# A change to a kernel

A Trainium2 kernel in raw Bass. Each change is traced through the code before it is run; then its result is given, and at the end why.

## The inputs

From the reference program:

~~~python
kernel_name = 'mk_conv_seq_d1_conv_nchw512_1da565'
_drawn_inputs = setup_inputs
def setup_inputs(seed: int = 0):
    np.random.seed(seed)
    _w = jnp.asarray
    def _rec_inputs():
        import jax
        import jax.numpy as jnp
        _gk = jax.random.key(seed)
        x = 7.22e-05 + 1 * jax.random.normal(jax.random.fold_in(_gk, 1), (16, 512, 32, 32), jnp.float32)
        return x
    x = _rec_inputs()
    def _L0_conv_setup():
        import jax, jax.numpy as jnp
        import numpy as np
        NUM_HEADS = 8
        NUM_GROUPS = 32
        EPS = 1e-05
        def group_norm(x, w, b):
            B, C, H, W = x.shape
            xg = x.reshape(B, NUM_GROUPS, -1)
            mean = xg.mean(axis=-1, keepdims=True)
            var = xg.var(axis=-1, keepdims=True)
            xg = (xg - mean) * jax.lax.rsqrt(var + EPS)
            return xg.reshape(B, C, H, W) * w[None, :, None, None] + b[None, :, None, None]
        key = jax.random.key(seed)
        ks = jax.random.split(key, 3)
        B, C, H, W = (16, 512, 32, 32)
        x = jax.random.normal(ks[0], (B, C, H, W), dtype=jnp.float32)
        norm_w = jnp.ones((C,), jnp.float32)
        norm_b = jnp.zeros((C,), jnp.float32)
        qkv_w = jax.random.normal(ks[1], (3 * C, C), dtype=jnp.float32) * C ** (-0.5)
        qkv_b = jnp.zeros((3 * C,), jnp.float32)
        proj_w = jax.random.normal(ks[2], (C, C), dtype=jnp.float32) * C ** (-0.5)
        proj_b = jnp.zeros((C,), jnp.float32)
        return {'x': x, 'norm_w': norm_w, 'norm_b': norm_b, 'qkv_w': qkv_w, 'qkv_b': qkv_b, 'proj_w': proj_w, 'proj_b': proj_b}
    _L0_conv_all = _L0_conv_setup()
    _L0_conv_in = {k: v for k, v in _L0_conv_all.items() if k in ('norm_w', 'norm_b', 'qkv_w', 'qkv_b', 'proj_w', 'proj_b', )}
    del _L0_conv_all
    return {
        "x": x,
        "L0_conv_norm_w": _L0_conv_in["norm_w"],
        "L0_conv_norm_b": _L0_conv_in["norm_b"],
        "L0_conv_qkv_w": _L0_conv_in["qkv_w"],
        "L0_conv_qkv_b": _L0_conv_in["qkv_b"],
        "L0_conv_proj_w": _L0_conv_in["proj_w"],
        "L0_conv_proj_b": _L0_conv_in["proj_b"],
    }
def setup_inputs(seed=0):
    import zlib
    import numpy as np
    out = dict(_drawn_inputs(seed))
    spreads = {'L0_conv_norm_w': (1.0, 0.2),
     'L0_conv_norm_b': (0.0, 0.1),
     'L0_conv_qkv_b': (0.0, 0.1),
     'L0_conv_proj_b': (0.0, 0.1)}
    factors = {}
    for name, (base, spread) in spreads.items():
        noise = np.random.default_rng([zlib.crc32(name.encode()), seed]).standard_normal(out[name].shape)
        drawn = base * np.exp(spread * noise) if base else spread * noise
        out[name] = jnp.asarray(drawn.astype(out[name].dtype))
    for name, factor in factors.items():
        out[name] = (out[name] * factor).astype(out[name].dtype)
    return out
~~~

## The kernel

This version passes the check below. Parts that the changes do not touch are left out, as marked.

~~~python
from contextlib import ExitStack
from dataclasses import dataclass
import numpy as np
import concourse.bass as bass
from concourse import mybir
ALU = mybir.AluOpType
ACT = mybir.ActivationFunctionType
AX_X = mybir.AxisListType.X
F32 = mybir.dt.float32
F16 = mybir.dt.float16
P = 128
GROUPS = 32
EPS = 1e-5
TINY = 1e-30
P_SHIFT = 6.0 * float(np.log(2.0))
STRIDE = 8
def ds(start, size):
    return bass.ds(start, size)
@dataclass(frozen=True)
class Step:
    loop: object
    k: int
    def __add__(self, n):
        return Step(self.loop, self.k + n)
    def __sub__(self, n):
        return Step(self.loop, self.k - n)
    def of_image(self):
        return Step(self.loop, self.k - self.k % 4)
    def at(self, a, b=0):
        return a * self.k + b if self.loop is None else self.loop * (STRIDE * a) + (a * self.k + b)
def build_attention_block(nc, x, norm_w, norm_b, qkv_w, qkv_b, proj_w, proj_b, ident_in, group_in, out):
    B, C, H, W = x.shape
    L = H * W
    HEADS = 8
    D = C // HEADS
    CT = C // P
    LT = L // P
    PAIRS = HEADS // 2
    T = B * PAIRS
    HALF = L // 2
    QT = HALF // P
    SLOTS = LT
    ROWS = 3 * C + C
    RT = ROWS // P
    AHEAD = CT + 2
    SCALE = float(D) ** -0.5
    assert D == 64 and HALF == 512 and CT == 4 and LT == 8 and PAIRS == CT and T % 2 == 0
    BLOCKS = 8
    ROW = 32
    K0, K1, Q0, Q1, V0, V1, O0, O1 = range(8)
    FIRST = ((0, K0), (0, K1), (0, Q0), (0, Q1), (0, V0), (0, V1), (1, K0))
    MAXES_AHEAD = 10
    x_tiles = x.rearrange("b (t p) h w -> (b t) p (h w)", p=P)
    out_tiles = out.rearrange("b (t p) h w -> (b t) p (h w)", p=P)
    value_rows = nc.dram_tensor("value_rows", [2, C], F32, kind="Internal").ap()
    neg_rows = nc.dram_tensor("neg_rows", [4, HALF], F32, kind="Internal").ap()
    inverse_sums = nc.dram_tensor("inverse_sums", [4, HALF], F32, kind="Internal").ap()
    with ExitStack() as ctx:
        def sb(name, shape, dt=F32):
            return ctx.enter_context(nc.sbuf_tensor(name, shape, dt))
        def sem(name):
            return ctx.enter_context(nc.semaphore(name))
        def sems(name):
            return [sem(f"{name}{i}") for i in range(2)]
        w_hi = sb("w_hi", [P, CT, ROWS], F16)
        w_lo = sb("w_lo", [P, CT, ROWS], F16)
# ... lines 67 to 69 left out
        o_lo = sb("o_lo", [P, 2 * PAIRS, L], F16)
        x_norm = sb("x_norm", [P, L])
        x_res = [sb(f"x_res{i}", [P, HALF]) for i in range(2)]
        y_tile = [sb(f"y_tile{i}", [P, HALF]) for i in range(2)]
# ... lines 74 to 77 left out
        k_lo = [sb(f"k_lo{i}", [P, L], F16) for i in range(2)]
        v = [sb(f"v{i}", [P, LT, P]) for i in range(2)]
        shift = [sb(f"shift{i}", [P, 2, HALF]) for i in range(2)]
        prob_all = sb("prob_all", [P, SLOTS, 2, HALF])
# ... lines 82 to 118 left out
        def w_row(t):
            return row_homes[t // 8][:, (t % 8) * C : (t % 8 + 1) * C]
        def w_rows(t):
            return row_homes[t // 8][:, (t % 8) * C : (t % 8 + 4) * C].rearrange("p (t c) -> p t c", c=C)
        def x_home(m):
            home = (o_hi, o_lo)[m // CT][:, 2 * (m % CT) : 2 * (m % CT) + 2, :]
            return home.rearrange("p a l -> p (a l)").bitcast(F32)
        rows = key_sums_all[:, 0:2].rearrange("p i h l -> p (i h l)").rearrange("p (r c) -> p r c", r=4)
        NORM_W, NORM_B, V_BIAS, V_SCALE = range(4)
        score = [ctx.enter_context(nc.psum_tensor(f"score{i}", [P, 2, HALF], F32)) for i in range(2)]
        maxes = ctx.enter_context(nc.psum_tensor("maxes", [P, 2, HALF], F32))
        pv = ctx.enter_context(nc.psum_tensor("pv", [P, HALF], F32))
        side = ctx.enter_context(nc.psum_tensor("side", [P, HALF], F32))
# ... lines 132 to 149 left out
        s_gvar = sem("s_gvar")
        s_vareps = sem("s_vareps")
# ... lines 152 to 158 left out
        s_qklo = sem("s_qklo")
# ... lines 160 to 182 left out
        s_omul = sem("s_omul")
        s_ohi = sem("s_ohi")
        s_olo = sem("s_olo")
        s_passed = {name: sem(f"s_passed_{name}") for name in ("sp", "act", "dve")}
        block = ctx.enter_context(nc.Block())
        def steps(eng, pair, flush):
            def one(t, before=True, qkv=True, ahead=True, norm=True, proj=True):
                pair(t, t.k % 2, before=before, qkv=qkv, ahead=ahead, norm=norm, proj=proj)
            for k in range(PAIRS + 1):
                one(Step(None, k), before=k > 0, proj=k >= PAIRS)
            rounds = (T - AHEAD - PAIRS - 1) // STRIDE
            with eng.Fori(0, rounds) as i:
                for k in range(STRIDE):
                    one(Step(i, PAIRS + 1 + k))
            for k in range(PAIRS + 1 + rounds * STRIDE, T):
                one(Step(None, k), qkv=k < T - 1, ahead=k < T - 2, norm=k < T - AHEAD)
            flush()
        def side_groups(t):
            k = t.k if t.loop is None else PAIRS
            qkv = t.loop is not None or k < T - 1
            ahead = t.loop is not None or k < T - 2
            proj = k >= PAIRS
            return [(t + 1, K1) if qkv else None, (t + 1, V0) if qkv else None,
                    (t + 1, Q0) if qkv else None, (t + 1, V1) if qkv else None,
                    (t + 1, Q1) if qkv else None, (t - PAIRS, O0) if proj else None,
                    (t + 2, K0) if ahead else None, (t - PAIRS, O1) if proj else None]
        def side_before_has_output(t):
            return t.loop is not None or t.k - 1 >= PAIRS
        def side_before(t, b):
            groups = (side_groups(t - 1) if t.loop is not None or t.k > 0 else [(Step(None, 1), K0)]) + side_groups(t)[:b]
            return [g for g in groups if g][-1]
        def side_number(t, b):
            if t.loop is not None:
                return t.at(8, len(FIRST) - 2 * PAIRS + b)
            return len(FIRST) + sum(g is not None for k in range(t.k) for g in side_groups(Step(None, k))) + sum(
                g is not None for g in side_groups(t)[:b])
        ALL_USES = len(FIRST) + 6 * T - 7 + 2 * (T - PAIRS)
        @block.sync
        def _(sp):
            def wait_passed(semaphore, value):
                sp.wait_ge(semaphore, value)
                sp.sem_inc(s_passed["sp"], 1)
            sp.dma_start(rows[:, NORM_W, :], norm_w.rearrange("(a c) -> a c", a=1).to_broadcast([P, C])).then_inc(s_setup_in, 16)
            sp.dma_start(rows[:, NORM_B, :], norm_b.rearrange("(a c) -> a c", a=1).to_broadcast([P, C])).then_inc(s_setup_in, 16)
            with nc.allow_non_contiguous_dma(reason="biases, once"):
                sp.dma_start(bias_in[:, 0 : RT - CT], qkv_b.rearrange("(t p) -> p t", p=P)).then_inc(s_setup_in, 16)
                sp.dma_start(bias_in[:, RT - CT : RT], proj_b.rearrange("(t p) -> p t", p=P)).then_inc(s_setup_in, 16)
            sp.dma_start(ident[:], ident_in).then_inc(s_setup_in, 16)
            sp.dma_start(group_mean[:], group_in).then_inc(s_setup_in, 16)
            for m in range(AHEAD):
                sp.dma_start(x_home(m), x_tiles[m, :, :]).then_inc(s_xn, 16)
            qkv_rows = qkv_w.rearrange("(t p) c -> p t c", p=P)
            for part in (2, 0, 1):
                sp.dma_start(w_rows(CT * part), qkv_rows[:, CT * part : CT * (part + 1), :]).then_inc(s_w_in[part], 16)
            sp.dma_start(w_rows(3 * CT), proj_w.rearrange("(t p) c -> p t c", p=P)).then_inc(s_w_in[3], 16)
            sp.wait_ge(s_vscale, 1)
            with nc.allow_non_contiguous_dma(reason="scales and biases, once"):
                sp.dma_start(value_rows[0, :].rearrange("(t p) -> p t", p=P), row_scale[:, 2 * CT : 3 * CT]).then_inc(s_vscale_out, 16)
                sp.dma_start(value_rows[1, :].rearrange("(t p) -> p t", p=P), bias[:, 2 * CT : 3 * CT]).then_inc(s_vscale_out, 16)
# ... lines 242 to 244 left out
            def load_x(m):
                sp.dma_start(x_norm[:], x_tiles[ds(m.at(1), 1), :, :].rearrange("a p l -> p (a l)")).then_inc(s_xn, 16)
            def spread_maxima(t, qh):
                wait_passed(s_mboth, t.at(2, qh + 1))
                rows_of = neg_rows[2 * qh : 2 * qh + 2, :]
                sp.dma_start(rows_of.rearrange("h (p j) -> p h j", j=QT), neg_both[qh][:]).then_inc(s_mdram[qh], 16)
                wait_passed(s_mdram[qh], t.at(16, 32))
                for h in range(2):
                    sp.dma_start(shift[qh][:, h, :], neg_rows[2 * qh + h : 2 * qh + h + 1, :].to_broadcast([P, HALF])).then_inc(s_shift[qh], 16)
            def sum_columns(t):
                wait_passed(s_zrow, t.at(1, 1))
                for row in range(4):
                    sp.dma_start(z_cols[:, row, :], z_rows[ROW * row : ROW * row + 1, :]).then_inc(s_zcols, 16)
            def denominators(t):
                wait_passed(s_zinv, t.at(1, 1))
                wait_passed(s_denom, t.at(64, 64))
                sp.dma_start(inverse_sums.rearrange("h (p j) -> p h j", j=QT), z_inv[:]).then_inc(s_zdram, 16)
                wait_passed(s_omul, t.at(2, 2))
                wait_passed(s_zdram, t.at(16, 32))
                for row in range(4):
                    qh, h = divmod(row, 2)
                    sp.dma_start(denom[qh][D * h : D * h + D, :], inverse_sums[row : row + 1, :].to_broadcast([D, HALF])).then_inc(s_denom, 16)
            def load_residual(o):
                wait_passed(s_y, o.at(2, 2))
                for qh in range(2):
                    sp.dma_start(x_res[qh][:], x_tiles[ds(o.at(1), 1), :, qh * HALF : (qh + 1) * HALF].rearrange("a p l -> p (a l)")).then_inc(s_res[qh], 16)
            def store(o, qh):
                wait_passed(s_y, o.at(2, 2 + qh + 1))
                sp.dma_start(out_tiles[ds(o.at(1), 1), :, qh * HALF : (qh + 1) * HALF].rearrange("a p l -> p (a l)"), y_tile[qh][:]).then_inc(s_out[qh], 16)
            spread_maxima(Step(None, 0), 0)
            def pair(t, par, before, qkv, ahead, norm, proj):
                if norm:
                    wait_passed(s_hlo, t.at(1, AHEAD))
                    load_x(t + AHEAD)
                if side_before_has_output(t):
                    store(t - 1 - PAIRS, 1)
                if before:
                    sum_columns(t - 1)
                if before:
                    denominators(t - 1)
                spread_maxima(t, 1)
                if proj:
                    load_residual(t - PAIRS)
                if qkv:
                    spread_maxima(t + 1, 0)
                if proj:
                    store(t - PAIRS, 0)
            def flush():
                last = Step(None, T - 1)
                sum_columns(last)
                store(last - PAIRS, 1)
                denominators(last)
                for k in range(T - PAIRS, T):
                    load_residual(Step(None, k))
                    for qh in range(2):
                        store(Step(None, k), qh)
# ... lines 301 to 304 left out
        def _(pe):
            pe.wait_ge(s_setup_in, 16 * 6)
            def group_product(m, n=1):
                pe.wait_ge(s_stats, m.at(1, n))
                pe.matmul(side[:, 0:n], group_mean[:], mean_var[:, 0:n, 0], start=True, stop=True).then_inc(s_gmean, n)
            def group_spread(m, n=1):
                pe.wait_ge(s_spread, m.at(1, n))
                pe.matmul(side[:, 8 : 8 + n], group_mean[:], spread[:, 0:n], start=True, stop=True).then_inc(s_gvar, n)
            group_product(Step(None, 0), AHEAD)
            group_spread(Step(None, 0), AHEAD)
            pe.wait_ge(s_vareps, AHEAD)
            for t in range(RT):
# ... lines 317 to 323 left out
            def projection_products(w0, rhs_hi, rhs_lo, slot, half, bank):
                cols = slice(half * HALF, (half + 1) * HALF)
                for c in range(CT):
                    r_hi, r_lo = (r[:, slot + c, cols] for r in (rhs_hi, rhs_lo))
                    pe.matmul(bank, w_hi[:, c, w0 : w0 + P], r_hi, start=(c == 0), stop=False)
                    pe.matmul(bank, w_hi[:, c, w0 : w0 + P], r_lo, start=False, stop=False)
                    mm = pe.matmul(bank, w_lo[:, c, w0 : w0 + P], r_hi, start=False, stop=(c == CT - 1))
                return mm
            def value_products(of, slot, vh, bank):
                for lt in range(4 * vh, 4 * vh + 4):
                    dst = bank[:, (lt % 4) * P : (lt % 4 + 1) * P]
                    for c in range(CT):
                        hh, hl = (h[:, slot + c, lt * P : (lt + 1) * P] for h in (h_hi, h_lo))
                        wh, wl = (w[:, c, 2 * C + P * of : 2 * C + P * (of + 1)] for w in (w_hi, w_lo))
                        pe.matmul(dst, hh, wh, start=(c == 0), stop=False)
                        pe.matmul(dst, hh, wl, start=False, stop=False)
                        mm = pe.matmul(dst, hl, wh, start=False, stop=(c == CT - 1))
                return mm
            def side_read(target, group):
                if group in (V0, V1):
                    pe.wait_ge(s_vnew, target.at(2, group - V0 + 1))
                elif group in (O0, O1):
                    pe.wait_ge(s_yproj, target.at(2, group - O0 + 1))
                else:
                    pe.wait_ge(s_qklo, target.at(4, group + 1))
            def side_product(target, group, bank=side[:]):
                slot = CT * (target.k // CT % 2)
                of = target.k % CT
                if group in (V0, V1):
                    mm = value_products(of, slot, group - V0, bank)
                elif group in (O0, O1):
                    mm = projection_products(3 * C + P * of, o_hi, o_lo, slot, group - O0, bank)
                elif group in (K0, K1):
                    mm = projection_products(C + P * of, h_hi, h_lo, slot, group - K0, bank)
                else:
                    mm = projection_products(P * of, h_hi, h_lo, slot, group - Q0, bank)
                mm.then_inc(s_side_full, 1)
            def max_tile(n, par, qh, i, bank=maxes, banks=1):
                j, kh = divmod(i, 2)
                if not (isinstance(n, int) and n < banks):
                    pe.wait_ge(s_maxed, n + 1 - banks)
                for h in range(2):
                    r = slice(D * h, D * h + D)
                    mm = pe.matmul(bank[:, h, :], q_hi[par][r, qh * HALF + j : (qh + 1) * HALF : QT],
                                   k_hi[par][r, kh * HALF : (kh + 1) * HALF], start=True, stop=True)
                mm.then_inc(s_max, 1)
            def scores(t, par, u):
                qh, kt = divmod(u, LT)
                if u == 0:
                    pe.wait_ge(s_qklo, t.at(4, 4))
                pe.wait_ge(s_sub, t.at(2 * LT, u + 1))
                cols = slice(qh * HALF, (qh + 1) * HALF)
                keys = slice(kt * P, (kt + 1) * P)
                half_rows = (slice(0, D), slice(D, P))
                for h, r in enumerate(half_rows):
                    pe.matmul(score[u % 2][:, h, :], k_hi[par][r, keys], q_hi[par][r, cols], start=True, stop=False)
                for h, r in enumerate(half_rows):
                    pe.matmul(score[u % 2][:, h, :], k_hi[par][r, keys], q_lo[par][r, cols], start=False, stop=False)
                for h, r in enumerate(half_rows):
                    mm = pe.matmul(score[u % 2][:, h, :], k_lo[par][r, keys], q_hi[par][r, cols], start=False, stop=True)
                mm.then_inc(s_full, 1)
            def values(t, par, u):
                qh, kt = divmod(u, LT)
                if u == 0:
                    pe.wait_ge(s_vnew, t.at(2, 2))
                if u == 0 and (t.loop is not None or t.k > 0):
                    pe.wait_ge(s_zrow, t.at(1))
                if kt == 0:
                    pe.wait_ge(s_oraw, t.at(2, qh + 1))
                pe.wait_ge(s_exp, t.at(2 * LT, u + 3))
                for h in range(2):
                    mm = pe.matmul(pv[D * h : D * h + D, :], v[par][:, kt, D * h : D * h + D], prob[u % SLOTS][:, h, :],
                                   start=(kt == 0), stop=(kt == LT - 1))
                mm.then_inc(s_pv, 1)
            def key_totals(t, par):
                pe.wait_ge(s_oraw, t.at(2, 3))
                pe.wait_ge(s_pool, t.at(14, 21))
                for row in range(4):
                    qh, h = divmod(row, 2)
                    mm = pe.matmul(pv[ROW * row : ROW * row + ROW, :], ones[:], key_sums[par][qh][:, h, :], start=True, stop=True)
                mm.then_inc(s_z, 1)
            pe.wait_ge(s_hlo, CT)
            for use, (target, group) in enumerate(FIRST):
                if use >= 2:
                    side_read(Step(None, FIRST[use - 2][0]), FIRST[use - 2][1])
                side_product(Step(None, target), group, turns[use % 2])
            pe.wait_ge(s_qkhi, 4)
            for n in range(MAXES_AHEAD):
                max_tile(n, 0, n // 8, n % 8, max_banks[n % 3], 3)
            def pair(t, par, before, qkv, ahead, norm, proj):
                for b in range(BLOCKS):
                    u = 2 * b
                    n = t.at(2 * LT, MAXES_AHEAD + 2 * b)
                    measured = b < 3 or qkv
                    step = 2 + 2 * b
                    if step < 8:
                        of_max = (par, 1, step)
                    elif step < 16:
                        of_max = (1 - par, 0, step - 8)
                    else:
                        of_max = (1 - par, 1, step - 16)
                    if measured:
                        if b == 3:
                            pe.wait_ge(s_qkhi, t.at(4, 4 + 3))
                        if b == 7:
                            pe.wait_ge(s_qkhi, t.at(4, 4 + 4))
                        max_tile(n, of_max[0], of_max[1], of_max[2])
                    scores(t, par, u)
                    scores(t, par, u + 1)
                    grouped = norm and b in (2, 4)
                    if grouped or side_groups(t)[b]:
                        side_read(*side_before(t, b))
                    if grouped and b == 2:
                        group_product(t + AHEAD)
                    if grouped and b == 4:
                        group_spread(t + AHEAD)
                    if b > 0:
                        values(t, par, u - 2)
                        values(t, par, u - 1)
                    elif before:
                        values(t - 1, 1 - par, 2 * LT - 2)
                        values(t - 1, 1 - par, 2 * LT - 1)
                    if measured:
                        max_tile(n + 1, of_max[0], of_max[1], of_max[2] + 1)
                    if side_groups(t)[b]:
                        target, group = side_groups(t)[b]
                        if group in (K1, K0):
                            pe.wait_ge(s_hlo, target.of_image().at(1, CT))
                        if group == O0:
                            pe.wait_ge(s_olo, t.of_image().at(2, 2))
                        if grouped and b == 2:
                            pe.wait_ge(s_spread, (t + AHEAD).at(1, 1))
                        if grouped and b == 4:
                            pe.wait_ge(s_vareps, (t + AHEAD).at(1, 1))
                        side_product(target, group)
                    if b == 0 and before:
                        key_totals(t - 1, 1 - par)
            def flush():
                last = Step(None, T - 1)
                for u in range(2 * LT - 2, 2 * LT):
                    values(last, 1, u)
                key_totals(last, 1)
                pe.wait_ge(s_zrow, T)
                pe.wait_ge(s_olo, 2 + 2 * T)
                side_read(Step(None, T - 1 - PAIRS), O1)
                for c in range(CT):
                    for group in (O0, O1):
                        if c > 0:
                            side_read(Step(None, T - PAIRS + c - 1), group)
                        side_product(Step(None, T - PAIRS + c), group, turns[group % 2])
            steps(pe, pair, flush)
        @block.scalar
        def _(act):
            act.sem_inc(s_exp, 2)
            act.sem_inc(s_oraw, 1)
            def normed_high(m, x_tile):
                act.wait_ge(s_xnorm, m.at(1, 1))
                act.sem_inc(s_passed["act"], 1)
                act.activation(h_hi[:, m.k % (2 * CT), :], x_tile, ACT.Copy).then_inc(s_hhi, 1)
            for m in range(AHEAD):
                normed_high(Step(None, m), x_home(m))
            for t in range(RT):
                act.wait_ge(s_wt, t + 1)
                act.activation(w_hi[:, :, t * P : (t + 1) * P], score[t % 2][:, 0, :].rearrange("p (c r) -> p c r", c=CT),
                               ACT.Copy).then_inc(s_whi, 1)
            def side_out(use, target, group, bank=side[:]):
                par = target.k % 2
                act.wait_ge(s_side_full, use + 1)
                if group in (V0, V1):
                    vh = group - V0
                    act.activation(v[par][:, 4 * vh : 4 * vh + 4, :].rearrange("p t d -> p (t d)"), bank, ACT.Copy).then_inc(s_vnew, 1)
                    return
                cols = slice((group % 2) * HALF, (group % 2 + 1) * HALF)
                column = (0 if group >= Q0 else PAIRS) + target.k % CT
                if group in (K0, K1):
                    act.activation(k_hi[par][:, cols], bank, ACT.Identity, bias=qk_bias[:, column : column + 1]).then_inc(s_qkhi, 1)
                    return
                act.activation(q_hi[par][:, cols], bank, ACT.Identity, bias=qk_bias[:, column : column + 1],
                               scale=qk_scale[:, column : column + 1]).then_inc(s_qkhi, 1)
                act.wait_ge(s_qkhi, target.at(4, group + 1))
                act.wait_ge(s_qklo, target.at(4, group))
                act.activation(q_rest[:], q_hi[par][:, cols], ACT.Identity, bias=qk_bias[:, column : column + 1],
                               scale=-1.0).then_inc(s_qrest, 1)
            def projected(use, o, qh, bank=side[:]):
                r = 3 * CT + o.k % CT
                act.wait_ge(s_side_full, use + 1)
                act.wait_ge(s_out[qh], o.at(16, 16))
                act.activation(y_tile[qh][:], bank, ACT.Identity, bias=bias[:, r : r + 1], scale=row_scale[:, r : r + 1]).then_inc(s_yproj, 1)
            def exponentials(t, u):
                act.wait_ge(s_sub, t.at(2 * LT, u + 3))
                act.activation(prob[u % SLOTS], prob[u % SLOTS], ACT.Exp, bias=exp_bias[:, 0:1], scale=SCALE).then_inc(s_exp, 1)
            def spreads(m):
                act.wait_ge(s_gmean, m.at(1, 1))
                act.activation(neg_mean[:], side[:, 0:1], ACT.Copy, scale=-1.0).then_inc(s_dve, 1)
                act.activation(dev[:, 0:1], side[:, 0:1], ACT.Identity, bias=mean_var[:, 0, 0:1], scale=-1.0).then_inc(s_dve, 2)
                act.wait_ge(s_dve, m.at(3, 3))
                act.activation(spread[:, 0:1], dev[:, 0:1], ACT.Identity, bias=mean_var[:, 0, 1:2], scale=dev[:, 0:1]).then_inc(s_spread, 1)
            def variance(m):
                act.wait_ge(s_gvar, m.at(1, 1))
                act.activation(var_eps[:, 0:1], side[:, 8:9], ACT.Identity, bias=eps[:, 0:1]).then_inc(s_vareps, 1)
            def normalise(m, x_tile):
                act.wait_ge(s_rstd, m.at(1, 1))
                act.activation(norm_bias[:], neg_mean[:], ACT.Copy, scale=rstd[:, 0:1]).then_inc(s_nbias, 1)
                act.wait_ge(s_nbias, m.at(1, 1 - AHEAD))
                act.activation(x_tile, x_tile, ACT.Identity, bias=norm_bias[:, 0:1], scale=rstd[:, 0:1]).then_inc(s_xnorm, 1)
            def output(t, qh):
                act.wait_ge(s_pv, t.at(2 * LT, SLOTS + LT * (qh + 1)))
                if t.loop is not None or t.k > 0:
                    act.wait_ge(s_olo, t.at(2, qh - 1))
                act.activation(o_raw[t.k % 2][qh][:], pv[:], ACT.Copy).then_inc(s_oraw, 1)
            def total_rows(t):
                act.wait_ge(s_z, t.at(1, 3))
                act.wait_ge(s_zcols, t.at(64, 64))
                act.activation(z_rows[:], pv[:], ACT.Copy).then_inc(s_zrow, 1)
            def output_high(t, qh):
                act.wait_ge(s_omul, t.at(2, qh + 3))
                act.activation(o_hi[:, t.k % (2 * PAIRS), qh * HALF : (qh + 1) * HALF], o_raw[t.k % 2][qh][:], ACT.Copy).then_inc(s_ohi, 1)
            for use, (target, group) in enumerate(FIRST):
                side_out(use, Step(None, target), group, turns[use % 2])
            def pair(t, par, before, qkv, ahead, norm, proj):
                for b in range(BLOCKS):
                    if b == 1 and before:
                        total_rows(t - 1)
                    if norm and b == 2:
                        spreads(t + AHEAD)
                    if norm and b == 4:
                        variance(t + AHEAD)
                    if norm and b == 6:
                        normalise(t + AHEAD, x_norm[:])
                        normed_high(t + AHEAD, x_norm[:])
                    exponentials(t, 2 * b)
                    if b == 0 and before:
                        output(t - 1, 1)
                    if b == 4:
                        output(t, 0)
                    exponentials(t, 2 * b + 1)
                    if b == 3 and before:
                        output_high(t - 1, 0)
                        output_high(t - 1, 1)
                    if side_groups(t)[b]:
                        target, group = side_groups(t)[b]
                        if group >= O0:
                            projected(side_number(t, b), target, group - O0)
                        else:
                            side_out(side_number(t, b), target, group)
            def flush():
                last = Step(None, T - 1)
                output(last, 1)
                total_rows(last)
                for qh in range(2):
                    output_high(last, qh)
                for k in range(T - PAIRS, T):
                    for qh in range(2):
                        projected(ALL_USES + 2 * (k - T + PAIRS) + qh, Step(None, k), qh, turns[qh])
            steps(act, pair, flush)
        @block.vector
        def _(dve):
            chain = [0]
            def link(ins):
                chain[0] += 1
                ins.then_inc(s_setup_v, 1)
                dve.wait_ge(s_setup_v, chain[0])
            dve.sem_inc(s_y, 2)
            link(dve.memset(ones[:], 1.0))
            link(dve.memset(exp_bias[:], P_SHIFT))
            link(dve.memset(minus_half[:], -0.5))
            link(dve.memset(eps[:], EPS))
            for i in range(2):
                dve.sem_inc(s_mdram[i], 16)
            dve.sem_inc(s_sub, 2)
            dve.wait_ge(s_setup_in, 16 * 6)
            def statistics(m, x_tiles_in):
                n = len(x_tiles_in)
                dve.wait_ge(s_xn, m.at(16, 16 * n))
                for i, x_tile in enumerate(x_tiles_in):
                    for half in range(2):
                        dve.bn_stats(stats[:, i, half, :], x_tile[:, half * HALF : (half + 1) * HALF]).then_inc(s_bn, 1)
                dve.wait_ge(s_bn, m.at(2, 2 * n))
                dve.sem_inc(s_passed["dve"], 1)
                for i in range(n):
                    dve.bn_aggr(mean_var[:, i, :], stats[:, i, :, :].rearrange("p a s -> p (a s)")).then_inc(s_stats, 1)
            def first_spreads(n):
                dve.wait_ge(s_gmean, n)
                dve.tensor_copy(g_mean[:, 0:n], side[:, 0:n]).then_inc(s_dve, n)
                dve.wait_ge(s_dve, n)
                dve.tensor_tensor(dev[:, 0:n], mean_var[:, 0:n, 0], g_mean[:, 0:n], ALU.subtract).then_inc(s_dve, n)
                dve.wait_ge(s_dve, 2 * n)
                dve.tensor_tensor(dev2[:, 0:n], dev[:, 0:n], dev[:, 0:n], ALU.mult).then_inc(s_dve, n)
                dve.wait_ge(s_dve, 3 * n)
                dve.tensor_tensor(spread[:, 0:n], dev2[:, 0:n], mean_var[:, 0:n, 1], ALU.add).then_inc(s_spread, n)
            def first_variance(n):
                dve.wait_ge(s_gvar, n)
                dve.tensor_scalar(var_eps[:, 0:n], side[:, 8 : 8 + n], EPS, None, ALU.add).then_inc(s_vareps, n)
            def normalise(i, x_tile):
                dve.wait_ge(s_rstd, AHEAD)
                dve.tensor_scalar(x_tile, x_tile, g_mean[:, i : i + 1], rstd[:, i : i + 1], ALU.subtract, ALU.mult).then_inc(s_xnorm, 1)
            fold_scratch = (denom[0][:], denom[1][:], o_raw[0][0][:], o_raw[0][1][:])
            def fold_bias(t, bias_row):
                link(dve.tensor_tensor_reduce(fold_scratch[t % 4], w_row(t), rows[:, bias_row, :], 1.0, 0.0,
                                              ALU.mult, ALU.add, bias_w[:, t : t + 1]))
            def fold_scale(t, scale_row):
                scale = rows[:, scale_row : scale_row + 1, :].to_broadcast([P, 4, C])
                link(dve.tensor_tensor(w_rows(t), w_rows(t), scale, ALU.mult))
                link(dve.tensor_reduce(row_max[:, t : t + 4], w_rows(t), AX_X, ALU.max, apply_absolute_value=True))
            def fold(part):
                dve.wait_ge(s_w_in[part], 16)
                for t in range(CT * part, CT * (part + 1)):
                    fold_bias(t, NORM_B)
                fold_scale(CT * part, NORM_W)
            def scale_rows(t0, t1, with_bias):
                r = slice(t0, t1)
                link(dve.tensor_tensor(bias[:, r], bias_w[:, r], bias_in[:, r], ALU.add))
                if with_bias:
                    link(dve.tensor_scalar(bias_abs[:, r], bias[:, r], -1.0, None, ALU.mult))
                    link(dve.tensor_tensor(bias_abs[:, r], bias_abs[:, r], bias[:, r], ALU.max))
                    link(dve.tensor_tensor(row_max[:, r], row_max[:, r], bias_abs[:, r], ALU.max))
                link(dve.tensor_scalar(row_scale[:, r], row_max[:, r], TINY, None, ALU.max))
                link(dve.reciprocal(row_inv[:, r], row_scale[:, r]))
            def scaled_rows(t):
                dve.tensor_scalar(w_row(t), w_row(t), row_inv[:, t : t + 1], None, ALU.mult).then_inc(s_wrow, 1)
            def low_rows(t):
                dve.wait_ge(s_whi, t + 1)
                dve.tensor_tensor(w_lo[:, :, t * P : (t + 1) * P], score[t % 2][:, 0, :].rearrange("p (c r) -> p c r", c=CT),
                                  w_hi[:, :, t * P : (t + 1) * P], ALU.subtract).then_inc(s_wlo, 1)
# ... lines 648 to 664 left out
            for t in range(RT):
# ... lines 666 to 673 left out
                if t == 8:
                    fold_scale(3 * CT, V_SCALE)
                    scale_rows(3 * CT, RT, False)
            def side_low(target, group, bank=side[:]):
                par = target.k % 2
                cols = slice((group % 2) * HALF, (group % 2 + 1) * HALF)
                column = (0 if group >= Q0 else PAIRS) + target.k % CT
                if group in (K0, K1):
                    dve.wait_ge(s_qkhi, target.at(4, group + 1))
                    dve.scalar_tensor_tensor(k_lo[par][:, cols], bank, qk_bias[:, column : column + 1], k_hi[par][:, cols],
                                             ALU.add, ALU.subtract).then_inc(s_qklo, 1)
                else:
                    dve.wait_ge(s_qrest, target.at(2, group - Q0 + 1))
                    dve.scalar_tensor_tensor(q_lo[par][:, cols], bank, qk_scale[:, column : column + 1], q_rest[:],
                                             ALU.mult, ALU.add).then_inc(s_qklo, 1)
            def reduce_max(n, qh, i, bank=maxes):
                j, kh = divmod(i, 2)
                dve.wait_ge(s_max, n + 1)
                dve.tensor_reduce(neg_max[qh][:, :, j, kh], bank[:], AX_X, ALU.max, negate=True).then_inc(s_maxed, 1)
            def max_columns(t, qh):
                dve.wait_ge(s_maxed, t.at(16, 8 * qh + 8))
                dve.wait_ge(s_mdram[qh], t.at(16, 16))
                dve.tensor_reduce(neg_both[qh][:], neg_max[qh][:], AX_X, ALU.min).then_inc(s_mboth, 1)
            def shifted(t, u):
                qh, kt = divmod(u, LT)
                if kt == 0:
                    dve.wait_ge(s_shift[qh], t.at(32, 32))
                dve.wait_ge(s_full, t.at(2 * LT, u + 1))
                dve.wait_ge(s_pv, t.at(2 * LT, u + 1))
                dve.wait_ge(s_pool, t.at(14, 7 * qh + max(kt, 1)))
                dve.tensor_tensor(prob[u % SLOTS], score[u % 2][:], shift[qh][:], ALU.add).then_inc(s_sub, 1)
            def inverses(t):
                dve.wait_ge(s_zcols, t.at(64, 128))
                dve.wait_ge(s_zdram, t.at(16, 16))
                dve.reciprocal(z_inv[:], z_cols[:]).then_inc(s_zinv, 1)
            for use in range(4):
                side_low(Step(None, 0), FIRST[use][1], turns[use % 2])
            side_low(Step(None, 1), K0)
            for n in range(8):
                reduce_max(n, 0, n, max_banks[n % 3])
            max_columns(Step(None, 0), 0)
            for n in range(8, MAXES_AHEAD):
                reduce_max(n, 1, n - 8, max_banks[n % 3])
            def pair(t, par, before, qkv, ahead, norm, proj):
                for b in range(BLOCKS):
                    n = t.at(2 * LT, MAXES_AHEAD + 2 * b)
                    step = 2 + 2 * b
                    qh = 0 if 8 <= step < 16 else 1
                    measured = b < 3 or qkv
                    if measured:
                        reduce_max(n, qh, step % 8)
                    if b > 0 and side_groups(t)[b - 1] and side_groups(t)[b - 1][1] < V0:
                        side_low(*side_groups(t)[b - 1])
                    shifted(t, 2 * b)
                    shifted(t, 2 * b + 1)
                    if measured:
                        reduce_max(n + 1, qh, step % 8 + 1)
                    if b == 2:
                        max_columns(t, 1)
                    if b == 6 and qkv:
                        max_columns(t + 1, 0)
                    if b == 1 and before:
                        inverses(t - 1)
                    if norm and b == 0:
                        statistics(t + AHEAD, [x_norm[:]])
            def flush():
                inverses(Step(None, T - 1))
            steps(dve, pair, flush)
        @block.gpsimd
        def _(pool):
            pool.sem_inc(s_pv, SLOTS)
            pool.sem_inc(s_pool, 7)
            pool.sem_inc(s_z, 2)
            pool.sem_inc(s_omul, 2)
            pool.sem_inc(s_zcols, 64)
            pool.sem_inc(s_zdram, 16)
            pool.sem_inc(s_denom, 64)
            pool.sem_inc(s_olo, 2)
            for i in range(2):
                pool.sem_inc(s_out[i], 16)
            def inverse_spread(m, n=1):
                pool.wait_ge(s_vareps, m.at(1, n))
                pool.tensor_tensor(rstd[:, 0:n], var_eps[:, 0:n], minus_half[:, 0:n], ALU.pow).then_inc(s_rstd, n)
            def normed_low(m, x_tile):
                pool.wait_ge(s_hhi, m.at(1, 1))
                hi, lo = (h[:, m.k % (2 * CT), :] for h in (h_hi, h_lo))
                pool.tensor_tensor(lo, x_tile, hi, ALU.subtract).then_inc(s_hlo, 1)
            pool.wait_ge(s_setup_v, 3)
            inverse_spread(Step(None, 0), AHEAD)
            for m in range(AHEAD):
                normed_low(Step(None, m), x_home(m))
            def add_keys(t, u):
                qh, kt = divmod(u, LT)
                if kt == 0:
                    return
                acc = key_sums[t.k % 2][qh]
                pool.wait_ge(s_exp, t.at(2 * LT, u + 3))
                if kt == 1:
                    pool.wait_ge(s_z, t.at(1, 1))
                    pool.tensor_tensor(acc, prob[u % SLOTS - 1], prob[u % SLOTS], ALU.add).then_inc(s_pool, 1)
                else:
                    pool.wait_ge(s_pool, t.at(14, 7 * qh + 7 + kt - 1))
                    pool.tensor_tensor(acc, acc, prob[u % SLOTS], ALU.add).then_inc(s_pool, 1)
            def add_residual(o, qh):
                pool.wait_ge(s_yproj, o.at(2, qh + 1))
                pool.wait_ge(s_res[qh], o.at(16, 16))
                pool.tensor_tensor(y_tile[qh][:], y_tile[qh][:], x_res[qh][:], ALU.add).then_inc(s_y, 1)
            def divide(t, qh):
                out = o_raw[t.k % 2][qh]
                pool.wait_ge(s_denom, t.at(64, 128))
                pool.wait_ge(s_oraw, t.at(2, qh + 2))
                pool.tensor_tensor(out[:], out[:], denom[qh][:], ALU.mult).then_inc(s_omul, 1)
            def output_low(t, qh):
                pool.wait_ge(s_ohi, t.at(2, qh + 1))
                lo, hi = (o[:, t.k % (2 * PAIRS), qh * HALF : (qh + 1) * HALF] for o in (o_lo, o_hi))
                pool.tensor_tensor(lo, o_raw[t.k % 2][qh][:], hi, ALU.subtract).then_inc(s_olo, 1)
            def pair(t, par, before, qkv, ahead, norm, proj):
                for b in range(BLOCKS):
                    if norm and b == 5:
                        inverse_spread(t + AHEAD)
                    if norm and b == 6:
                        normed_low(t + AHEAD, x_norm[:])
                    if b == 0 and side_before_has_output(t):
                        add_residual(t - 1 - PAIRS, 1)
                    if b == 6 and proj:
                        add_residual(t - PAIRS, 0)
                    add_keys(t, 2 * b)
                    add_keys(t, 2 * b + 1)
                    if before:
                        for qh in range(2):
                            if b == 2:
                                divide(t - 1, qh)
                            if b == 4:
                                output_low(t - 1, qh)
            def flush():
                add_residual(Step(None, T - 1 - PAIRS), 1)
                for qh in range(2):
                    divide(Step(None, T - 1), qh)
                    output_low(Step(None, T - 1), qh)
                for k in range(T - PAIRS, T):
                    for qh in range(2):
                        add_residual(Step(None, k), qh)
            steps(pool, pair, flush)
_INS = ["x", "L0_conv_norm_w", "L0_conv_norm_b", "L0_conv_qkv_w", "L0_conv_qkv_b", "L0_conv_proj_w", "L0_conv_proj_b"]
def kernel(**inputs):
    import numpy as _np
    import concourse.bacc as _bacc
    from concourse import mybir as _mybir
    from concourse.bass_utils import run_bass_kernel_spmd as _run
    nc = _bacc.Bacc("TRN2", target_bir_lowering=False, num_devices=1)
    arrays, args = {}, []
    channels_per_group = inputs["x"].shape[1] // GROUPS
    constants = {
        "identity": _np.eye(P, dtype=_np.float32),
        "group_average": _np.kron(_np.eye(P // channels_per_group), _np.full((channels_per_group,) * 2, 1.0 / channels_per_group)).astype(_np.float32),
    }
    for name in _INS + list(constants):
        a = _np.ascontiguousarray(inputs[name] if name in inputs else constants[name])
        arrays[f"in_{name}"] = a
        args.append(nc.dram_tensor(f"in_{name}", a.shape, _mybir.dt.from_np(a.dtype), kind="ExternalInput").ap())
    y = nc.dram_tensor("out_y", inputs["x"].shape, _mybir.dt.float32, kind="ExternalOutput").ap()
    build_attention_block(nc, *args, y)
    r = _run(nc, [arrays], core_ids=[0])
    return r.results[0]["out_y"]
~~~

## The check

Each version is built for the chip and then run in the instruction-level simulator with its race detector on. The run must end, and the outputs must be finite and agree with the reference within bounds. A version can fail by a data race, a semaphore race, a deadlock, NaN or inf, wrong values, a read of memory that it has not written, or a refusal by the build. The simulator fills memory that was never written with NaN and refuses most reads of bytes that still belong to an earlier tile. The race detector takes semaphore waits and drains, with what follows from them, as order. Queue order serves between TensorE's matmuls and transposes, except in the row-tile case below; on another engine it does not order a compute instruction's write after an earlier compute instruction's read, whatever the distance. It also counts as data races, when nothing orders them, two engines on one PSUM bank and 32-partition quadrant, reads included; two matmuls from different row tiles of one tiling mode into one bank and quadrant; and two Pool instructions in which different Q7 cores both read or both write the same 16 partitions, the cores being counted from each operand's start partition. A wait on an engine's compute instruction covers its earlier compute instructions. Most reads of SBUF or PSUM bytes last written under another tensor's name are refused, padding included.

## Change 1, to the kernel above

~~~diff
--- before.py
+++ after.py
@@ -206,6 +206,8 @@
                     (t + 1, Q0) if qkv else None, (t + 1, V1) if qkv else None,
                     (t + 1, Q1) if qkv else None, (t - PAIRS, O0) if proj else None,
                     (t + 2, K0) if ahead else None, (t - PAIRS, O1) if proj else None]
+        def normed_before(t):
+            return t.loop is not None or 0 < t.k <= T - AHEAD
         def side_before_has_output(t):
             return t.loop is not None or t.k - 1 >= PAIRS
         def side_before(t, b):
@@ -422,6 +424,12 @@
                         of_max = (1 - par, 0, step - 8)
                     else:
                         of_max = (1 - par, 1, step - 16)
+                    if norm and b in (3, 5):
+                        side_read(*side_before(t, b))
+                        if b == 3:
+                            group_product(t + AHEAD)
+                        else:
+                            group_spread(t + AHEAD)
                     if measured:
                         if b == 3:
                             pe.wait_ge(s_qkhi, t.at(4, 4 + 3))
@@ -430,37 +438,34 @@
                         max_tile(n, of_max[0], of_max[1], of_max[2])
                     scores(t, par, u)
                     scores(t, par, u + 1)
-                    grouped = norm and b in (2, 4)
-                    if grouped or side_groups(t)[b]:
-                        side_read(*side_before(t, b))
-                    if grouped and b == 2:
-                        group_product(t + AHEAD)
-                    if grouped and b == 4:
-                        group_spread(t + AHEAD)
-                    if b > 0:
-                        values(t, par, u - 2)
-                        values(t, par, u - 1)
-                    elif before:
-                        values(t - 1, 1 - par, 2 * LT - 2)
-                        values(t - 1, 1 - par, 2 * LT - 1)
-                    if measured:
-                        max_tile(n + 1, of_max[0], of_max[1], of_max[2] + 1)
+                    if b % 2 == 1:
+                        if b == 1 and before:
+                            key_totals(t - 1, 1 - par)
+                        if measured:
+                            max_tile(n + 1, of_max[0], of_max[1], of_max[2] + 1)
                     if side_groups(t)[b]:
                         target, group = side_groups(t)[b]
                         if group in (K1, K0):
                             pe.wait_ge(s_hlo, target.of_image().at(1, CT))
                         if group == O0:
                             pe.wait_ge(s_olo, t.of_image().at(2, 2))
-                        if grouped and b == 2:
+                        side_read(*side_before(t, b))
+                        if norm and b == 3:
                             pe.wait_ge(s_spread, (t + AHEAD).at(1, 1))
-                        if grouped and b == 4:
+                        if norm and b in (5, 6):
                             pe.wait_ge(s_vareps, (t + AHEAD).at(1, 1))
                         side_product(target, group)
-                    if b == 0 and before:
-                        key_totals(t - 1, 1 - par)
+                    if b % 2 == 0:
+                        if measured:
+                            max_tile(n + 1, of_max[0], of_max[1], of_max[2] + 1)
+                        for back in (4, 3, 2, 1):
+                            if b > 0:
+                                values(t, par, u - back)
+                            elif before:
+                                values(t - 1, 1 - par, 2 * LT - back)
             def flush():
                 last = Step(None, T - 1)
-                for u in range(2 * LT - 2, 2 * LT):
+                for u in range(2 * LT - 4, 2 * LT):
                     values(last, 1, u)
                 key_totals(last, 1)
                 pe.wait_ge(s_zrow, T)
@@ -540,32 +545,37 @@
                 act.activation(o_hi[:, t.k % (2 * PAIRS), qh * HALF : (qh + 1) * HALF], o_raw[t.k % 2][qh][:], ACT.Copy).then_inc(s_ohi, 1)
             for use, (target, group) in enumerate(FIRST):
                 side_out(use, Step(None, target), group, turns[use % 2])
+            def side_evacuated(t, b):
+                if side_groups(t)[b]:
+                    target, group = side_groups(t)[b]
+                    if group >= O0:
+                        projected(side_number(t, b), target, group - O0)
+                    else:
+                        side_out(side_number(t, b), target, group)
             def pair(t, par, before, qkv, ahead, norm, proj):
                 for b in range(BLOCKS):
                     if b == 1 and before:
-                        total_rows(t - 1)
-                    if norm and b == 2:
+                        output(t - 1, 1)
+                    if b == 5:
+                        output(t, 0)
+                    if norm and b == 3:
                         spreads(t + AHEAD)
-                    if norm and b == 4:
+                    if norm and b == 5:
                         variance(t + AHEAD)
-                    if norm and b == 6:
+                    if norm and b == 7:
                         normalise(t + AHEAD, x_norm[:])
                         normed_high(t + AHEAD, x_norm[:])
                     exponentials(t, 2 * b)
-                    if b == 0 and before:
-                        output(t - 1, 1)
-                    if b == 4:
-                        output(t, 0)
+                    if b == 1 and before:
+                        total_rows(t - 1)
+                    if b % 2 == 1:
+                        side_evacuated(t, b)
                     exponentials(t, 2 * b + 1)
-                    if b == 3 and before:
+                    if b == 4 and before:
                         output_high(t - 1, 0)
                         output_high(t - 1, 1)
-                    if side_groups(t)[b]:
-                        target, group = side_groups(t)[b]
-                        if group >= O0:
-                            projected(side_number(t, b), target, group - O0)
-                        else:
-                            side_out(side_number(t, b), target, group)
+                    if b % 2 == 0:
+                        side_evacuated(t, b)
             def flush():
                 last = Step(None, T - 1)
                 output(last, 1)
@@ -722,19 +732,21 @@
                     measured = b < 3 or qkv
                     if measured:
                         reduce_max(n, qh, step % 8)
-                    if b > 0 and side_groups(t)[b - 1] and side_groups(t)[b - 1][1] < V0:
-                        side_low(*side_groups(t)[b - 1])
+                    if b == 2 and before:
+                        inverses(t - 1)
                     shifted(t, 2 * b)
+                    if b % 2 == 1 and measured:
+                        reduce_max(n + 1, qh, step % 8 + 1)
                     shifted(t, 2 * b + 1)
-                    if measured:
+                    if b % 2 == 0 and measured:
                         reduce_max(n + 1, qh, step % 8 + 1)
                     if b == 2:
                         max_columns(t, 1)
                     if b == 6 and qkv:
                         max_columns(t + 1, 0)
-                    if b == 1 and before:
-                        inverses(t - 1)
-                    if norm and b == 0:
+                    if side_groups(t)[b] and side_groups(t)[b][1] < V0:
+                        side_low(*side_groups(t)[b])
+                    if norm and b == 2:
                         statistics(t + AHEAD, [x_norm[:]])
             def flush():
                 inverses(Step(None, T - 1))
@@ -789,10 +801,10 @@
                 pool.tensor_tensor(lo, o_raw[t.k % 2][qh][:], hi, ALU.subtract).then_inc(s_olo, 1)
             def pair(t, par, before, qkv, ahead, norm, proj):
                 for b in range(BLOCKS):
-                    if norm and b == 5:
+                    if norm and b == 6:
                         inverse_spread(t + AHEAD)
-                    if norm and b == 6:
-                        normed_low(t + AHEAD, x_norm[:])
+                    if b == 0 and normed_before(t):
+                        normed_low(t - 1 + AHEAD, x_norm[:])
                     if b == 0 and side_before_has_output(t):
                         add_residual(t - 1 - PAIRS, 1)
                     if b == 6 and proj:
@@ -801,7 +813,7 @@
                     add_keys(t, 2 * b + 1)
                     if before:
                         for qh in range(2):
-                            if b == 2:
+                            if b == 3:
                                 divide(t - 1, qh)
                             if b == 4:
                                 output_low(t - 1, qh)
~~~

### Trace

1. Hunks in order.
 - `normed_before` is a new helper.
 - PE: `group_product` and `group_spread` (bank `side`) move to the heads of b=3 and b=5. `values` (bank `pv`, `prob`, `v`) run in fours on even blocks. `key_totals` moves to b=1. The second `max_tile` comes before the side product in odd blocks and after it in even ones. The vareps wait applies at b 5 and 6.
 - PE flush: values 12..15.
 - ACT: `output` moves to b 1 and 5, spreads/variance/normalise to 3/5/7, `total_rows` after exp 2, side evacuation between the exponentials in odd blocks, `output_high` to b=4.
 - DVE: inverses move to the head of b=2, `side_low` to the same block's end, statistics to the end of b=2, and the second reduction sits between the shifts in odd blocks.
 - Pool: `inverse_spread` moves to b=6, `normed_low` to b=0 of the next pair, divide to b=3.

2. Constants: T=64, AHEAD=6, rounds=(64-6-5)//8=6. Loop pairs are 5..52 and the tail is 53..63. `norm` holds for k<58. `normed_before` holds for k=1..58, covering m=6..63, so every ACT `normed_high` has one `normed_low`. Pair 5, the first loop trip, follows unrolled pair 4, so m=10 is covered.

3. Can SP `load_x` overwrite `x_norm` early? It waits `s_hlo >= t+6`. The low part for m=t+5 gives exactly t+6 and is now at Pool b=0 of t, fed by ACT b=7 of t-1. Neither needs anything from SP's pair t. K0 at PE b=6 with t+2=4j needs 4j+4=t+6, the same increment. For t=58 that is 64, which is met.

4. Are `h_hi` and `h_lo` overwritten while being read? At t=4j+2, m=t+6 replaces image j, whose last product is (t+1,Q1) at b=4. ACT consumed `s_side_full` for it before b=7, and Pool follows through `s_hhi`. Closed.

5. `pv` at pair t.
 - b=0 runs values(t-1,12..15), bringing `s_pv` to 16t+8. ACT b=1 `output(t-1,1)` waits 16(t-1)+24=16t+8, giving `s_oraw`=2t+1.
 - PE b=1 `key_totals(t-1)` waits 2(t-1)+3=2t+1 and `s_pool` 14t+7. ACT copies `pv` on `s_z >= t+2`.
 - PE b=2 values(t,0) wait `s_oraw >= 2t+1` and `s_zrow >= t`.
 - values(t,7) ends b=4, `output(t,0)` waits 16t+16 at b=5, and values(t,8) at b=6 wait 2t+2. No overlap on the bank.
 - In pair 0 no values run at b=0. The flush finishes 12..15 before `key_totals(last)`.

6. Do fours of values starve the eight `prob` slots? `shifted(t,u)` waits `s_pv >= 16t+u+1`, met by value u-8. Shifts 8..11 (b 4,5) need values 0..3 (b=2). Shifts 12..15 (b 6,7) need 4..7 (b=4). Shifts (t+1,0..3) need 8..11 (b=6), and (t+1,4..7) need 12..15 (b=0 of t+1, while the shifts start at b=2). Values 4..7 need exp 7, issued at ACT b=3. No cycle.

7. `v[1-par]`: V0 of t+1 is produced at b=1, after values(t-1,15) on PE in b=0, and ACT writes only after `s_side_full`. The delayed readers are still covered.

8. `side` at b=3: `side_read` gives (t+1,Q0), `s_qklo >= 4t+7`, which DVE raises at the end of b=2, followed by the statistics. `group_product` then writes, ACT spreads reads at its b=3 head, and V1 waits `s_spread`. That increment follows both ACT reads of the bank.
 At b=5: Q1's low at the end of DVE b=4, `group_spread`, ACT variance, then O0 waits `s_vareps`. For t<4 there is no O0; the `norm and b in (5, 6)` test makes K0 wait. Norm pairs always have V1 and K0.

9. `side_low` order stays K1, Q0, Q1, K0, so after Q1 `s_qklo`=4t+8 and K0 of t+2 gives 4t+9, as `target.at(4, group+1)` expects. Does the earlier K0 write hurt `k_lo[par]`? It covers the first half of the keys, while scores 12..15 read kt 4..7, the second half. Scores 8..11 precede the K0 product. Closed by the `s_side_full` to `s_qkhi` chain.

10. `maxes`: each tile waits for the preceding reduction. In odd blocks PE issues tile n+1 before the side product, and DVE takes it before the second shift. In even blocks both are later. DVE b=2 `max_columns(t,1)` needs 16t+16, reached by n+1=16t+15. At b=6 tile 16t+23 gives 16t+24. `neg_max[1]` is next written at b=7, after the `s_shift[1]` wait that descends from `s_mboth`; `neg_max[0]` is likewise behind `s_shift[0]`.

11. Is there a cycle through inverses at DVE b=2? It waits `s_zcols >= 64t+64`. That needs SP `sum_columns(t-1)`, after `load_x` (Pool b=0), `store(t-5,1)` (Pool b=0) and `total_rows` (ACT b=1). `total_rows` needs PE `key_totals` and exp 2, whose shift precedes on DVE. PE reaches `key_totals` with scores 2,3 needing only shifts 0,1. No return edge.

12. Next comes SP `denominators(t-1)`, waiting `s_omul >= 2t`, the divides of t-2. Then Pool b=3 divides and ACT b=4 `output_high` waits 2t+1 and 2t+2. Pool b=4 `output_low` follows, and PE b=5 O0 waits `2*of_image+2`; at t=4j that is 8j+2, raised by `output_low(4j-1,1)`. Pool b=4 first needs exp 9, which ACT issues before `output_high`. Shift 8 needs `spread_maxima(t,1)`, queued after denominators and fed by DVE b=2. Closed.

13. Block b=7: ACT normalise needs `s_rstd` from Pool b=6, which needs vareps from ACT b=5. `projected` O1 sits before exp 15, and PE's O1 needs K0's low at DVE b=6 end plus shift 13 through the scores. It also needs `s_out[1]` from `store(t-5,1)`, early in SP pair t. Neither requires exp 15.

14. Reuse of the small buffers: `var_eps` is rewritten after ACT saw `s_rstd`. `norm_bias` is rewritten after ACT waited `s_xnorm`. `z_cols` is rewritten after SP waited `s_zinv`. `o_raw` is rewritten behind `s_olo` 2t-1 or 2t-2. No operand changes its shape, engine or memory. `turns` and `max_banks` are left out; their startup uses are unchanged, and tile 10 at pair 0 waits for ten reductions.

15. No fault was found. The riskiest new access is the batched `values` against `pv` and `prob`. It is closed by `pe.wait_ge(s_oraw, t.at(2, qh + 1))`, the `s_zrow` wait and the `s_pv` wait in `shifted`. The close second is `group_spread` on `side`, closed by the b 5/6 vareps wait. The forecast is a pass.

Verdict before the run: it passes the check (chance of passing: 90 in 100).

### Result

The version passed the check. It also gave the right result on a Trainium2 chip.

## Why change 1 passed

A near version failed with a data race:

~~~text
PsumBankConflict: PSUM bank conflict (core 0): PE WRITE(side) and the earlier Activation READ(side) both use PSUM bank 7, partitions 0-31, and nothing orders them: the earlier instruction is Activation instruction #53 and engine PE is only synchronized with Activation instructions through #51.
Prior Instruction I-11809 : ACT Activation wait:S[s_gvar]>=7 out=[dt.float32@var_eps_set:[[6, 128], [1, 1]]] in=[dt.float32@side_set+8:[[512, 128], [1, 1]], dt.float32@eps_set:[[1, 128], [1, 1]], 1, 0] func=ActivationFunctionType.Identity  update:S[s_vareps]++1
[cut]
~~~

From that version to this one:

~~~diff
--- before.py
+++ after.py
@@ -453,5 +453,5 @@
                         if norm and b == 3:
                             pe.wait_ge(s_spread, (t + AHEAD).at(1, 1))
-                        if norm and b == 5:
+                        if norm and b in (5, 6):
                             pe.wait_ge(s_vareps, (t + AHEAD).at(1, 1))
                         side_product(target, group)
~~~

The easiest break is bank `side` in norm pairs with t<4. `group_spread` now heads b=5 and writes `side[:, 8 : 8 + n]`, and ACT's `variance` reads `side[:, 8:9]` and raises `s_vareps`. The wait that protects this read sits inside `if side_groups(t)[b]:`. At b=5 the group is O0, which is None while k<PAIRS, so the next bank writer is K0 at b=6. K0's `side_read` names (t+1, Q1), already met through `s_qklo`, and does not cover `variance`. Only `if norm and b in (5, 6)` gives K0 the wait `s_vareps >= t+7`.

The near version had `b == 5`. Its message shows ACT at `S[s_gvar]>=7`, which is m=6, pair 0, reading `side_set+8`, and a PE write to `side` in bank 7 with PE ordered only through Activation #51, not #53. The write is likely K0's first matmul; the message does not name it.

The kernel before the change placed `group_spread` and the wait in b=4, where Q1 exists in every norm pair. The deciding rule is in the message, and the Trainium skill's page "PSUM — Partial Sum Buffer" agrees: two engines on one bank and quadrant need an order, reads included, even at different columns. The near version on a chip: not run.

The trace in hindsight. The forecast was right. Step 8 decided it: for t<4 there is no O0 at b=5, and the `b in (5, 6)` test puts the `s_vareps` wait on K0. Step 15 ranks the `values` batching first and `group_spread` second; the near version's run shows what the line behind the second prevents. The pass agrees with the slot and `pv` counts of steps 5 and 6 and with the finding of no cycle in steps 11 to 13. Step 14 leaves the startup lines of `turns` and `max_banks` unread and says so.

To carry over. When a PSUM producer moves to another block of a software pipeline, check that the wait guarding its reader is not nested under a group that is absent in the first or last pairs; if it is, the next writer of that bank needs the wait.
